# A change to a kernel

A Trainium2 kernel in Tile. Each change is traced through the code before it is run; then its result is given, and at the end why.

## The inputs

The reference program's inputs, by name, type and shape:

~~~text
x: float32 [8, 512, 256]
itok_B_0_7: int32 [8]
condB_tauraws: float32 [8]
cond_256: float32 [8, 64]
condB_bn2: float32 [8]
cond_1024: float32 [8, 256]
L0_cond_weight: float32 [8, 256, 256]
L0_cond_bias: float32 [8, 256]
L0_attn_Wq: float32 [256, 256]
L0_attn_Wk: float32 [256, 256]
L0_attn_Wv: float32 [256, 256]
L0_attn_Wo: float32 [256, 256]
L0_attn_G1: float32 [256, 16]
L0_attn_G2: float32 [16, 256]
L0_attn_gamma: float32 [256]
L0_attn_beta: float32 [256]
L0_attn_theta: float32 [16, 1, 16]
L0_cond2_tau_ctx: float32 []
L0_cond2_Wg: float32 [256, 512]
L0_cond2_bg: float32 [256]
L0_cond2_Wn1: float32 [64, 256]
L0_cond2_bn1: float32 [64]
L0_cond2_Wsoma: float32 [256, 256]
L0_cond2_bsoma: float32 [256]
L0_cond2_Wtemp: float32 [256, 256]
L0_cond2_btemp: float32 [256]
L0_cond2_Wout: float32 [256, 256]
L0_cond2_gamma: float32 [256]
L0_cond2_beta: float32 [256]
L0_ffn_w_gate: float32 [1024, 256]
L0_ffn_w_up: float32 [1024, 256]
L0_ffn_w_down: float32 [256, 1024]
~~~

## The kernel

This version passes the check below. Parts that the changes do not touch are left out, as marked.

~~~python
import math
from contextlib import ExitStack
import concourse.bass as bass
import concourse.tile as tile
from concourse import mybir
from concourse.masks import make_identity
from concourse._compat import with_exitstack
F32 = mybir.dt.float32
BF = mybir.dt.bfloat16
I32 = mybir.dt.int32
AF = mybir.ActivationFunctionType
ALU = mybir.AluOpType
AX = mybir.AxisListType
P = 128
EPS = 1e-5
MAGIC = 12582912.0
CH = 32
TWO_PI_1 = 6.28125
TWO_PI_2 = 0.001934051513671875
TWO_PI_3 = 1.2556659146e-06
INV_TWO_PI = 0.15915494309189535
HALF_PI = 1.5707963267948966
PI_BELOW = 3.1415925
class Clock:
    MATMULS = {"ptr": 0.069, "po": 0.028, "pg": 0.125, "pgt": 0.26, "pm": 0.26}
    TABLES = {AF.Gelu: 1, AF.Silu: 2, AF.Exp: 3, AF.Ln: 4, AF.Sin: 5}
    HOP = 0.08
    def __init__(self):
        self.at = {e: 0.0 for e in ("tensor", "vector", "scalar", "gpsimd", "sync", "queue")}
        self.gaps = {e: [] for e in ("vector", "scalar", "gpsimd", "sync")}
        self.used = {}
        self.free = {}
        self.table = 0
        self.tiling = None
        self.warm = 0.0
    def span(self, ap):
        (row, rows), *rest = ap.ap
        part, lo = divmod(ap.offset, row)
        return part, part + rows, lo, lo + sum(abs(step) * (n - 1) for step, n in rest) + 1
    def when(self, ap, last=0):
        p, q, lo, hi = self.span(ap)
        spans = self.used.get(ap.name, {})
        return max([v[last] for (a, b, c, d), v in spans.items() if a < q and p < b and c < hi and lo < d], default=0.0)
    def touch(self, ap, end, write):
        v = self.used.setdefault(ap.name, {}).setdefault(self.span(ap), [0.0, 0.0])
        if write:
            v[0] = max(v[0], end)
        v[1] = max(v[1], end)
    def left(self, ap):
        return max([v[1] for v in self.used.get(ap.name, {}).values()], default=0.0)
    def follow(self, new, old):
        self.free[new.name] = self.left(old)
    def cost(self, engine, op, out, ins, kw):
        size = lambda ap: math.prod(ap.shape[1:])
        n = max(size(ap) for ap in [out] + ins)
        if engine == "tensor":
            rows, cols, n = ins[0].shape[0], size(ins[0]), size(out)
            rows, cols = ((32, 64, 128)[(v > 32) + (v > 64)] for v in (rows, cols))
            cycles = (2 if op == "transpose" else 4) if ins[0].dtype == F32 else 1
            work = max(n * cycles / 2400.0 * rows * cols / (P * P), 0.034)
            work = self.MATMULS.get(out.name.split("_")[0], work)
            change = 0.1 if (rows, cols) != self.tiling else 0.0
            self.tiling = rows, cols
            return work + change
        if engine == "vector":
            if op in ("tensor_scalar", "tensor_copy", "memset"):
                return 0.17 + 0.00062 * n
            return (0.1 + 0.00217 * n) if op == "tensor_tensor_scan" else 0.13 + 0.00108 * n
        if engine == "scalar":
            func = kw.get("func", AF.Copy)
            table = self.TABLES.get(func, self.table)
            load = 1.3 if table != self.table else 0.0
            self.table = table
            return load + 0.165 + 0.0009 * n + (0.2 if "accum_out" in kw else 0.0)
        if op in ("tensor_tensor", "memset", "iota", "tensor_mul", "tensor_add", "tensor_copy"):
            return 0.42 + 0.17 * n if n < 8 else 0.16 + 0.0023 * n
        return 0.2 + 0.05 * n if n < 8 else 0.3
    def place(self, engine, start, work):
        gaps = self.gaps[engine]
        for i, (a, b) in enumerate(gaps):
            at = max(a, start)
            if at + work <= b:
                gaps[i : i + 1] = [g for g in ((a, at), (at + work, b)) if g[1] - g[0] > 0.1]
                return at + work
        at = max(start, self.at[engine])
        if at > self.at[engine] + 0.1:
            gaps.append((self.at[engine], at))
            del gaps[:-64]
        self.at[engine] = at + work
        return at + work
    def account(self, engine, op, args, kw):
        aps = [v for v in list(args) + list(kw.values()) if isinstance(v, bass.AP)]
        outs = [v for v in (args[0] if args else kw["out"], kw.get("accum_out")) if isinstance(v, bass.AP)]
        ins = [v for v in aps if not any(v is o for o in outs)]
        if op == "activation":
            kw = dict(kw, func=args[2])
        start = self.at[engine] if engine == "tensor" else 0.0
        on_chip = [v for v in ins if v.space != bass.MemoryType.DRAM]
        for v in on_chip:
            start = max(start, self.when(v) + self.HOP)
        for v in outs:
            if v.space != bass.MemoryType.DRAM:
                start = max(start, self.free.get(v.name, 0.0) + self.HOP)
                if engine != "tensor":
                    start = max(start, self.when(v, last=1) + self.HOP)
        if op == "dma_start":
            size = math.prod(outs[0].shape) * (4 if outs[0].dtype == F32 else 2)
            start = self.place(engine, start, 1.2 if "transpose" in kw else 0.05)
            self.at["queue"] = max(self.at["queue"], start) + size / 230e3
            end = max(self.at["queue"], start + 1.0) + 2.0
        else:
            work = self.cost(engine, op, outs[0], on_chip, kw)
            if engine == "tensor":
                idle = start - self.at[engine]
                if idle > 2.0:
                    self.warm = start + 3.5
                if start < self.warm:
                    work *= 2.0
                self.at[engine] = start + work
                end = start + work + 0.2
            else:
                end = self.place(engine, start, work)
        for v in on_chip:
            self.touch(v, end, False)
        for v in outs:
            if v.space != bass.MemoryType.DRAM:
                self.touch(v, end, True)
class Engine:
    def __init__(self, clock, name, engine):
        self.clock, self.name, self.engine = clock, name, engine
    def __getattr__(self, op):
        issue = getattr(self.engine, op)
        def on_the_clock(*args, **kw):
            made = issue(*args, **kw)
            if op != "value_load":
                self.clock.account(self.name, op, args, kw)
            return made
        return on_the_clock
class Pool:
    def __init__(self, clock, pool, bufs):
        self.clock, self.pool, self.bufs, self.last = clock, pool, bufs, {}
    def tile(self, shape, dtype, tag=None, name=None):
        made = self.pool.tile(shape, dtype, tag=tag or name, name=name)
        last = self.last.setdefault(tag or name, [])
        if len(last) == self.bufs:
            self.clock.follow(made, last.pop(0))
        last.append(made)
        return made
    def free(self, tag):
        last = self.last.get(tag, ())
        return self.clock.left(last[0]) if len(last) == self.bufs else 0.0
@with_exitstack
def adaln_attn_ffn_kernel(ctx: ExitStack, tc: tile.TileContext, a: dict, out: bass.AP):
    nc = tc.nc
    x = a["x"]
    B, T, C = x.shape
    NT = T // P
    KC = C // P
    NS = a["weightT"].shape[0]
    H, HD = 16, 16
    NG = 4
    D = a["blend"].shape[0]
    HN = a["wn1T"].shape[1]
    INNER = a["w_gateT"].shape[1]
    KI = INNER // P
    clock = Clock()
    engines = {n: Engine(clock, n, getattr(nc, n)) for n in ("tensor", "vector", "scalar", "gpsimd", "sync")}
    te, ve, ac, gp, sy = engines.values()
    def pool(name, bufs, **kw):
        return Pool(clock, ctx.enter_context(tc.tile_pool(name=name, bufs=bufs, **kw)), bufs)
    cp = pool("const", 1)
    ps = pool("ps", 4, space=bass.MemoryType.PSUM)
    ps_t = pool("ps_t", 1, space=bass.MemoryType.PSUM)
    p1, p2, p3, p4, p6 = (pool(f"p{n}", n) for n in (1, 2, 3, 4, 6))
    def bank(name, dtype=F32):
        return ps.tile([P, 512 if dtype == F32 else 1024], dtype, tag="ps", name=name)
    def four_banks(name):
        return ps_t.tile([P, 4, 512], F32, tag="ptr", name=name)
    def needs(*aps, banks=(ps, "ps"), when=lambda: True):
        def ready():
            return max([clock.when(v) for v in aps] + [banks[0].free(banks[1])]) if when() else None
        return ready
    def paced(*aps):
        return lambda: max([clock.when(v) for v in aps] + [clock.at["vector"] - 1.0])
    ident = cp.tile([P, P], F32, name="ident")
    make_identity(nc, ident)
    ident_bf = cp.tile([P, P], BF, name="ident_bf")
    ve.tensor_copy(ident_bf, ident)
    ones = cp.tile([P, P], F32, name="ones")
    ve.memset(ones, 1.0)
    minus_half = cp.tile([P, 1], F32, name="minus_half")
    ve.memset(minus_half, -0.5)
    causal = cp.tile([P, 64], F32, name="causal")
# ... lines 194 to 203 left out
    own = cp.tile([P, 2, 2, HD], F32, name="own")
# ... lines 205 to 207 left out
    sid_t = cp.tile([1, B], I32, name="sid_t")
    sy.dma_start(sid_t, a["sid"].rearrange("(o n) -> o n", o=1))
    def load_input(b):
        xs = p4.tile([P, NT, C], F32, tag="x", name=f"x_{b}")
        sy.dma_start(xs, x[b].rearrange("(t p) c -> p t c", p=P))
        sid = sy.value_load(sid_t[0:1, b : b + 1], min_val=0, max_val=NS - 1)
        wt = p1.tile([P, KC, C], F32, tag="wt", name=f"wt_{b}")
        sy.dma_start(
            wt,
            a["weightT"].rearrange("s (k p) o -> s p k o", p=P)[bass.ds(sid, 1)].rearrange("s p k o -> (s p) k o"),
        )
        bt = p2.tile([P, KC], F32, tag="bt", name=f"bt_{b}")
        sy.dma_start(bt, a["biasT"][bass.ds(sid, 1)].rearrange("s p k -> (s p) k"))
        return xs, wt, bt
    first_input = load_input(0)
    def load_w(name, src, eng=None):
        rows, cols = src.shape
        t = cp.tile([P, rows // P, cols], F32, name=name)
        (eng or sy).dma_start(t, src.rearrange("(k p) n -> p k n", p=P))
        return t
    def load_row(name, src):
        t = cp.tile([P, src.shape[0]], F32, name=name)
        sy.dma_start(t, src.partition_broadcast(P))
        return t
    theta_c = cp.tile([P, NG], F32, name="theta_c")
    ac.dma_start(theta_c, a["theta_c"])
    wkq = cp.tile([P, KC, 2, C], F32, name="wkq")
    for i, n in enumerate(("wk", "wq")):
        ac.dma_start(wkq[:, :, i, :], a[n].rearrange("(k p) n -> p k n", p=P))
    wv = load_w("wv", a["wv"], eng=ac)
    wo = load_w("wo", a["wo"])
    g1 = cp.tile([P, KC, 32], F32, name="g1")
    ve.memset(g1, 0.0)
    sy.dma_start(g1[:, :, :HD], a["g1"].rearrange("(k p) n -> p k n", p=P))
    g2 = cp.tile([64, C], F32, name="g2")
    ve.memset(g2, 0.0)
    for u in range(2):
        sy.dma_start(g2[32 * u : 32 * u + HD, :], a["g2"])
    gamma_a = load_row("gamma_a", a["gamma_a"])
    beta_a = load_row("beta_a", a["beta_a"])
    w = {}
    tau = p1.tile([P, D + 1], F32, tag="tau", name="tau")
    sy.dma_start(tau, a["taus"].partition_broadcast(P))
    blend = p1.tile([D, C], F32, tag="square", name="blend")
    sy.dma_start(blend, a["blend"])
    raws = {}
    def load_raw(n, *places):
        rows, cols = a[n].shape
        half = rows // P // 2
        raws[n] = [
            place.tile([P, half * cols], F32, tag=tag, name=f"{n}_raw_{s}") for s, (place, tag) in enumerate(places)
        ]
        for s, raw in enumerate(raws[n]):
            sy.dma_start(
                raw.rearrange("p (k n) -> p k n", k=half), a[n].rearrange("(s k p) n -> s p k n", p=P, s=2)[s]
            )
    load_raw("w_gateT", (p2, "h"), (p2, "h"))
    for n in ("wgT", "wn1T", "wsomaT"):
        w[n] = load_w(n, a[n])
    load_raw("w_upT", (p1, "cT"), (p1, "gated"))
    w["wn2"] = cp.tile([P, D], F32, name="wn2")
    w["bn1"] = cp.tile([P, 1], F32, name="bn1")
    for s in range(2):
        sy.dma_start(w["wn2"][HN * s : HN * (s + 1), :], a["wn2T"])
        sy.dma_start(w["bn1"][HN * s : HN * (s + 1), :], a["bn1"].rearrange("(p o) -> p o", o=1))
    w["bn2"] = load_row("bn2", a["bn2"])
    for n in ("bsoma", "btemp"):
        w[n] = cp.tile([P, KC], F32, name=n)
        sy.dma_start(w[n], a[n])
    w["bg"] = load_row("bg", a["bg"])
    load_raw("w_downT", (p1, "c2"), (p1, "og"))
    for n in ("wtempT", "woutT"):
        w[n] = load_w(n, a[n])
    for n in ("gamma_c", "beta_c"):
        w[n] = load_row(n, a[n])
    def chunk(t):
        return slice(t * P, (t + 1) * P)
    diag = p1.tile([P, NG, P], F32, tag="tgate", name="diag")
    for g in range(NG):
        ve.tensor_scalar(diag[:, g, :], ident, theta_c[:, g : g + 1], None, ALU.mult)
    theta = bank("theta")
    te.matmul(theta, ones, diag.rearrange("p g n -> p (g n)"), start=True, stop=True)
    posn = p1.tile([P, NT], F32, tag="posn", name="posn")
    gp.iota(posn, pattern=[[P, NT]], base=0, channel_multiplier=1, allow_small_or_imprecise_dtypes=True)
    half_pi = cp.tile([P, 1], F32, name="half_pi")
    ve.memset(half_pi, HALF_PI)
    ang = p1.tile([P, NT, H, HD], F32, tag="soma", name="ang")
    for t in range(NT):
        ve.tensor_scalar(
            ang[:, t],
            theta.rearrange("p (h e d) -> p h e d", e=2, d=HD)[:, :, 0, :],
            posn[:, t : t + 1],
            None,
            ALU.mult,
        )
    turns = p1.tile([P, NT, H, HD], F32, tag="x2T", name="turns")
    ve.tensor_scalar(turns, ang, INV_TWO_PI, MAGIC, ALU.mult, ALU.add)
    ve.tensor_scalar(turns, turns, -MAGIC, None, ALU.add)
    for part in (TWO_PI_1, TWO_PI_2, TWO_PI_3):
        ve.scalar_tensor_tensor(ang, turns, -part, ang, ALU.mult, ALU.add)
    ve.tensor_scalar(ang, ang, PI_BELOW, -PI_BELOW, ALU.min, ALU.max)
    ve.scalar_tensor_tensor(turns, ang, -1.0, ang, ALU.mult, ALU.max)
    cs = cp.tile([P, NT, NG * P], F32, name="cs")
    cs_by_head = cs.rearrange("p t (h e d) -> p (t h) e d", e=2, d=HD)
    ac.activation(cs_by_head[:, :, 1, :], ang.rearrange("p t h d -> p (t h) d"), AF.Sin)
    ac.activation(
        cs_by_head[:, :, 0, :], turns.rearrange("p t h d -> p (t h) d"), AF.Sin, bias=half_pi, scale=-1.0
    )
    vz_bufs = []
    for i in range(3):
        vz = cp.tile([P, 2, H // 2, 4, HD], F32, name=f"vz{i}")
        gp.memset(vz, 0.0)
        vz_bufs.append(vz)
    def layer_stats(src, mv_row):
        st = p3.tile([P, nc.vector.BN_STATS_DIM], F32, tag="bn", name="bn")
        ve.bn_stats(st, src)
        ve.bn_aggr(mv_row, st)
    def layer_rstd(mv, name):
        r = p2.tile([P, 2], F32, tag="rstd", name=name)
        gp.tensor_scalar(r, mv[:, :, 1], 4.0 * EPS, None, ALU.add)
        gp.tensor_tensor(r, r, minus_half.to_broadcast([P, 2]), ALU.pow)
        return r
    def attention(b, xs, wt, bt):
        xT = p1.tile([P, KC, T], F32, tag="xT", name=f"xT_{b}")
# ... lines 332 to 337 left out
        yT = p1.tile([P, KC, T], F32, tag="yT", name=f"yT_{b}")
        for o in range(KC):
# ... lines 340 to 342 left out
            ac.activation(yT[:, o, :], py, AF.Identity, bias=bt[:, o : o + 1])
        wt_free[0] = b + 1
        yield needs(yT)
        kTs, qTs, vzs, toks = {}, {}, {}, {}
        def project(t):
# ... lines 348 to 356 left out
            sg = p2.tile([P, 2, H, HD], F32, tag="sg", name=f"sg_{b}_{t}")
            ac.activation(sg.rearrange("p e h d -> p (e h d)"), pkq, AF.Silu)
            if u == 0:
                vzs[tp] = vz_bufs[(b * (NT // 2) + tp) % len(vz_bufs)]
                kTs[tp] = p2.tile([P, NG, 2 * P], F32, tag="kT", name=f"kT_{b}_{tp}")
                qTs[tp] = p2.tile([P, NG, 2 * P], F32, tag="qT", name=f"qT_{b}_{tp}")
            ac.copy(vzs[tp][:, u, :, 0:4:3, :], pv.rearrange("p (a e d) -> p a e d", e=2, d=HD))
            for i, n in enumerate("kq"):
                toks[t, i] = tok = p4.tile([P, NG * P], F32, tag="tok", name=f"{n}tok_{b}_{t}")
# ... lines 366 to 372 left out
        def turn(t, i):
            tp, u = divmod(t, 2)
            n, turned = (("k", kTs[tp]), ("q", qTs[tp]))[i]
            pt = bank(f"p{n}T_{b}_{t}")
            for g in range(NG):
                te.transpose(pt[:, chunk(g)], toks[t, i][:, chunk(g)], ident)
            ac.copy(turned[:, :, chunk(u)], pt.rearrange("p (g n) -> p g n", n=P))
        def states(t, tok):
# ... lines 381 to 393 left out
            for r in range(2):
                c = 2 * t + r
                if c:
                    sts[c] = p6.tile([P, NG, 2, 2 * HD], F32, tag="st", name=f"st_{b}_{c}")
# ... lines 398 to 404 left out
                new = p3.tile([P, P], F32, tag="total", name=f"total_{b}_{c}")
                src = pst[r].rearrange("p g f -> p (g f)")
                if c:
                    ve.tensor_add(new, src, total[0])
                else:
                    ve.tensor_copy(new, src)
                total[0] = new
        ets, aTs = {}, {}
        def energies(tp, hh):
# ... lines 414 to 423 left out
            for e in range(2):
                et = p4.tile([P, NG, 2, 64], F32, tag="et", name=f"et_{b}_{tp}_{2 * hh + e}")
# ... lines 426 to 431 left out
        def output(tp):
            qT, vz = qTs[tp], vzs[tp]
            po = [bank(f"po_{b}_{tp}_{r}")[:, :256].rearrange("p (h u n) -> p h u n", h=2, u=2) for r in range(2)]
            begun = set()
            def out(half, pair, u, r, *factors, last):
                q = 32 * pair
                te.matmul(po[r][q : q + 32, half, u, :], *factors, start=(r, q) not in begun, stop=last)
                begun.add((r, q))
            for u in range(2):
                for r in range(2):
# ... lines 442 to 448 left out
            for half in range(2):
                for u in range(2):
                    for e in range(2):
                        for turn in range(2):
                            for pair in range(4):
                                g, hh, r = 2 * half + pair // 2, pair % 2, (pair + turn) % 2
                                rows = slice(64 * r, 64 * (r + 1))
                                out(
# ... lines 457 to 461 left out
                                    ets[tp, hh, e][rows, g, u, :],
                                    last=half == 1 and u == 1 and e == 1,
                                )
            aTs[tp] = p2.tile([P, 2, 2 * P], F32, tag="aT", name=f"aT_{b}_{tp}")
            for r in range(2):
                ac.copy(aTs[tp].rearrange("p h (u r n) -> p h u r n", u=2, r=2)[:, :, :, r, :], po[r])
        def turned(t):
            yield needs(toks[t, 0])
            turn(t, 0)
            states(t, toks[t, 0])
            yield needs(toks[t, 1])
            turn(t, 1)
# ... lines 474 to 478 left out
        project(2)
        yield needs(toks[1, 0], when=lambda: tail[b - 1])
        yield from turned(1)
        yield needs(kTs[0], qTs[0])
# ... lines 483 to 487 left out
        energies(0, 1)
        yield needs(ets[0, 1, 1], sts[3], when=lambda: done[b - 1, "attention"])
        output(0)
        gp.tensor_add(xs, xs, beta_a.unsqueeze(1).to_broadcast([P, NT, C]))
# ... lines 492 to 504 left out
        g1T = p2.tile([64, T // 2], F32, tag="g1T", name=f"g1T_{b}")
# ... lines 506 to 516 left out
        for r in range(2):
            gate = p2.tile([P, 2, C], F32, tag="gate", name=f"gate_{b}_{r}")
            ac.activation(gate, pgts[r], AF.Tanh, scale=0.5)
            gates.append(gate)
        yield needs(kTs[1], qTs[1])
        energies(1, 1)
        og = p1.tile([P, NT, C], F32, tag="og", name=f"og_{b}")
        for tp in range(NT // 2):
# ... lines 525 to 536 left out
            mv = p2.tile([P, 2, 2], F32, tag="mv", name=f"mv_{b}_{t}")
            for u in range(2):
                ve.scalar_tensor_tensor(
                    og[:, t + u, :], gates[u][:, tp, :], 1.0, pw[:, u, :], ALU.add, ALU.mult
                )
                layer_stats(og[:, t + u, :], mv[:, u, :])
            rstd = layer_rstd(mv, f"rstd_a{b}_{t}")
            for u in range(2):
                ve.scalar_tensor_tensor(
                    og[:, t + u, :], og[:, t + u, :], mv[:, u, 0:1], gamma_a, ALU.subtract, ALU.mult
                )
                ve.scalar_tensor_tensor(
                    xs[:, t + u, :], og[:, t + u, :], rstd[:, u : u + 1], xs[:, t + u, :], ALU.mult, ALU.add
                )
        x2s[b] = xs
    def setup_cond2():
        ids = p1.tile([P, 1], I32, tag="ids", name="ids")
        gp.iota(ids, pattern=[[0, 1]], base=0, channel_multiplier=1)
        def of_ids(mask, scale, offset, name):
            part = p1.tile([P, 1], I32, tag="part", name=f"part_{name}")
            ve.tensor_scalar(part, ids, mask, None, ALU.bitwise_and)
            v = p1.tile([P, 1], F32, tag=name, name=name)
            ve.tensor_scalar(v, part, scale, offset, ALU.mult, ALU.add)
            return v
        place = of_ids(CH - 1, 1.0, 0.0, "place")
        left = of_ids(CH - 1, -1.0, float(CH - 1), "left")
        lag = p1.tile([P, CH], F32, tag="lag", name="lag")
        gp.iota(lag, pattern=[[1, CH]], base=0, channel_multiplier=0, allow_small_or_imprecise_dtypes=True)
        ve.tensor_scalar(lag, lag, place, None, ALU.subtract)
        within = p1.tile([P, CH], F32, tag="within", name="within")
        ve.tensor_scalar(within, lag, 0.0, None, ALU.is_ge)
        ve.tensor_scalar(lag, lag, 0.0, None, ALU.max)
        trace = of_ids(D - 1, 1.0, 0.0, "trace")
        end = of_ids(96, float(P // 32), float(CH), "end")
        half = of_ids(24, float(CH // D), 0.0, "half")
        ve.tensor_add(end, end, half)
        ve.tensor_scalar(half, half, float(P), float(2 * T), ALU.is_ge, ALU.mult)
        ve.tensor_add(end, end, half)
        own_trace = p1.tile([P, D], F32, tag="own_trace", name="own_trace")
        gp.iota(own_trace, pattern=[[1, D]], base=0, channel_multiplier=0, allow_small_or_imprecise_dtypes=True)
        ve.tensor_scalar(own_trace, own_trace, trace, None, ALU.is_equal)
        posn = p1.tile([P, T], F32, tag="tgate", name="posn")
# ... lines 579 to 584 left out
        )
        ve.tensor_scalar(posn, posn, end, None, ALU.subtract)
        behind = p1.tile([P, T], F32, tag="cq", name="behind")
        ve.tensor_scalar(behind, posn, 0.0, None, ALU.is_ge)
        ve.tensor_scalar(posn, posn, 0.0, 1.0, ALU.max, ALU.add)
        ve.tensor_scalar(w["btemp"], w["btemp"], 0.5, None, ALU.mult)
        w["tail"] = cp.tile([P, 4, D], F32, name="tail")
# ... lines 592 to 595 left out
        w["bw_c"] = cp.tile([P, KC, D], F32, name="bw_c")
        bw = w["bw_c"]
        red = p1.tile([P, KC], F32, tag="red", name="red")
        logits = ptb[:, : KC * D].rearrange("p (k d) -> p k d", d=D)
        ve.tensor_reduce(red, logits, AX.X, ALU.max)
        ve.tensor_sub(bw, logits, red.unsqueeze(2).to_broadcast([P, KC, D]))
        nsp = cp.tile([P, D + 1], F32, name="nsp")
        ve.scalar_tensor_tensor(nsp, tau, -1.0, tau, ALU.mult, ALU.max)
        ac.activation(nsp, nsp, AF.Exp, scale=-1.0)
        ac.activation(nsp, nsp, AF.Ln, bias=1.0)
        ve.scalar_tensor_tensor(nsp, tau, 0.0, nsp, ALU.max, ALU.add)
        ve.tensor_scalar(nsp, nsp, -1.0, None, ALU.mult)
        ve.tensor_mul(own_trace, own_trace, nsp[:, :D])
        nsp_r = p1.tile([P, 1], F32, tag="nsp_r", name="nsp_r")
        ve.tensor_reduce(nsp_r, own_trace, AX.X, ALU.add)
        tails = p1.tile([P, D], F32, tag="tails", name="tails")
# ... lines 612 to 614 left out
        w["alpha"] = cp.tile([P, 1], F32, name="alpha")
        ac.activation(w["alpha"], nsp[:, D : D + 1], AF.Exp)
        ac.activation(tails, tails, AF.Exp)
        w["reach"] = cp.tile([P, T], F32, name="reach")
        ac.activation(w["reach"], posn, AF.Exp, scale=nsp_r)
        w["decay"] = cp.tile([P, D, CH], F32, name="decay")
# ... lines 621 to 631 left out
        many = p1.tile([P, KC, P // D, D], F32, tag="ends", name="many")
        ve.tensor_copy(many, bw.unsqueeze(2).to_broadcast([P, KC, P // D, D]))
        w["bw_r"] = cp.tile([P, C], F32, name="bw_r")
# ... lines 635 to 640 left out
        means = p1.tile([P, KC], F32, tag="means", name="means")
# ... lines 642 to 645 left out
    def setup_ffn():
        w["wstep"] = cp.tile([P, 3], F32, name="wstep")
        for i, n in enumerate(("w_gateT", "w_upT", "w_downT")):
            rows, cols = a[n].shape
            half = rows // P // 2
            yield paced(*raws[n])
            sums = p2.tile([P, 2], F32, tag="sums", name=f"sums_{i}")
            for s, raw in enumerate(raws[n]):
                ve.tensor_reduce(sums[:, s : s + 1], raw, AX.X, ALU.add, apply_absolute_value=True)
            yield paced(sums)
            pt = four_banks(f"pwsum_{i}")[:, 0, :]
            for s in range(2):
                te.matmul(pt[:, :1], ones, sums[:, s : s + 1], start=s == 0, stop=s == 1)
            mean = w["wstep"][:, i : i + 1]
            ve.tensor_scalar(mean, pt[:, :1], 1.0 / (rows * cols), 1e-5, ALU.mult, ALU.max)
            inv = p2.tile([P, 1], F32, tag="winv", name=f"winv_{i}")
            ve.reciprocal(inv, mean)
            q = cp.tile([P, rows // P, cols], BF, name=n)
            w[n] = q
            for s, raw in enumerate(raws[n]):
                ve.tensor_scalar(raw, raw, inv, 1.0, ALU.mult, ALU.min)
                ve.tensor_scalar(raw, raw, -1.0, MAGIC, ALU.max, ALU.add)
                ve.tensor_scalar(
                    q[:, s * half : (s + 1) * half, :].rearrange("p k n -> p (k n)"), raw, -MAGIC, None, ALU.add
                )
                yield paced()
    def cond2(b):
        x2 = x2s[b]
        xT = p1.tile([P, KC, T], F32, tag="x2T", name=f"x2T_{b}")
        cT = p1.tile([P, KC, T], F32, tag="cT", name=f"cT_{b}")
# ... lines 676 to 694 left out
        h1 = p2.tile([P, T // 2], F32, tag="h1", name=f"h1_{b}")
        ac.activation(h1, ph, AF.Gelu, bias=w["bn1"])
        yield needs(xT)
        soma = p1.tile([P, KC, T], F32, tag="soma", name=f"soma_{b}")
        for o in range(KC):
            pso = bank(f"pso_{b}_{o}")
            for k in range(KC):
                te.matmul(pso, w["wsomaT"][:, k, chunk(o)], xT[:, k, :], start=k == 0, stop=k == KC - 1)
            ac.activation(soma[:, o, :], pso, AF.Gelu, bias=w["bsoma"][:, o : o + 1])
            yield needs(xT if o + 1 < KC else h1)
        mod = p2.tile([P, NT, D], F32, tag="mod", name=f"mod_{b}")
        pms = [bank(f"pm_{b}_{s}")[:, : 2 * D].rearrange("p (t d) -> p t d", t=2) for s in range(2)]
# ... lines 707 to 716 left out
        modt = p2.tile([P, NT, 4, D], F32, tag="modt", name=f"modt_{b}")
# ... lines 718 to 721 left out
        for d in range(0, D, 4):
            dm = p2.tile([P, NT, 4, CH], F32, tag="dm", name=f"dm_{b}_{d}")
# ... lines 724 to 727 left out
            )
            dms.append(dm)
        yield needs(cT)
        gated = p1.tile([P, NT, C], F32, tag="gated", name=f"gated_{b}")
        for t in range(0, NT, 2):
            pwg = bank(f"pwg_{b}_{t}").rearrange("p (t c) -> p t c", t=2)
            for u in range(2):
                for k in range(2 * KC):
                    src = xT if k < KC else cT
                    te.matmul(
                        pwg[:, u, :],
# ... lines 739 to 746 left out
            ve.scalar_tensor_tensor(gt, gt, 1.0, x2[:, t : t + 2, :], ALU.add, ALU.mult)
            yield needs(gated, modt) if t else needs(cT)
        ends = p1.tile([P, C], F32, tag="ends", name=f"ends_{b}")
        pc = bank(f"pc_{b}")[:, :C]
        for t in range(NT):
            te.matmul(
                pc[32 * t : 32 * (t + 1), :],
                modt[:, t].rearrange("p r d -> p (r d)"),
                gated[:, t, :],
                start=True,
                stop=True,
            )
        ve.tensor_mul(ends, pc, w["bw_r"])
        yield needs(ends)
        tempT = p1.tile([P, KC, T], F32, tag="cT", name=f"tempT_{b}")
        for k in range(KC):
            pr = bank(f"pr_{b}_{k}")
            te.matmul(pr, ends[:, chunk(k)], w["reach"], start=True, stop=True)
            ac.copy(tempT[:, k, :], pr)
        for d, dm in zip(range(0, D, 4), dms):
            for k in range(KC):
                yield needs(dm, banks=(ps_t, "ptr"))
                ptr = four_banks(f"ptr_{b}_{k}_{d}").rearrange("p r (e t n) -> p r e t n", e=4, t=NT)
                for t in range(NT):
                    for r in range(4):
                        rows = slice(CH * r, CH * (r + 1))
                        te.matmul(
                            ptr[:, r, :, t, :], gated[rows, t, chunk(k)], dm[rows, t], start=True, stop=True
                        )
                acc = tempT[:, k, :].rearrange("p (r m) -> p r m", r=4)
                for e in range(4):
                    ve.scalar_tensor_tensor(
                        acc,
                        ptr[:, :, e].rearrange("p r t n -> p r (t n)"),
                        w["bw_c"][:, k, d + e : d + e + 1],
                        acc,
                        ALU.mult,
                        ALU.add,
                    )
        for o in range(KC):
            yield needs(tempT)
            pgt = bank(f"ptg_{b}_{o}")
            for k in range(KC):
                te.matmul(
                    pgt,
                    w["wtempT"][:, k, chunk(o)],
                    tempT[:, k, :].rearrange("p (r t n) -> p t r n", r=4, n=CH),
                    start=k == 0,
                    stop=k == KC - 1,
                )
            gate = p1.tile([P, T], F32, tag="tgate", name=f"tgate_{b}_{o}")
            ac.activation(gate, pgt, AF.Tanh, bias=w["btemp"][:, o : o + 1], scale=0.5)
            ve.scalar_tensor_tensor(soma[:, o, :], gate, 1.0, soma[:, o, :], ALU.add, ALU.mult)
        yield needs(soma, when=lambda: done[0, "setup_ffn"] and begun[b - 1, "ffn"])
        c2 = p1.tile([P, NT, C], F32, tag="c2", name=f"c2_{b}")
        cq = p1.tile([P, NT, C], BF, tag="cq", name=f"cq_{b}")
        cqT = p2.tile([P, NT, KC, P], BF, tag="cqT", name=f"cqT_{b}")
        amax = p2.tile([P, NT], F32, tag="amax", name=f"amax_{b}")
        steps = p2.tile([P, 2, NT], F32, tag="steps", name=f"steps_{b}")
        for t in range(0, NT, 2):
            two = slice(t, t + 2)
            if t:
                yield needs(soma)
            pw = bank(f"pwo_{b}_{t}").rearrange("p (t c) -> p t c", t=2)
            squares = p2.tile([P, 2], F32, tag="squares", name=f"squares_{b}_{t}")
            for u in range(2):
                for k in range(KC):
                    te.matmul(
                        pw[:, u, :], soma[:, k, chunk(t + u)], w["woutT"][:, k, :], start=k == 0, stop=k == KC - 1
                    )
                square = p1.tile([P, C], F32, tag="square", name=f"square_{b}_{t + u}")
                ac.activation(square, pw[:, u, :], AF.Square, accum_out=squares[:, u : u + 1])
            ve.tensor_mul(c2[:, two, :], pw, w["gamma_c"].unsqueeze(1).to_broadcast([P, 2, C]))
            rstd = p2.tile([P, 2], F32, tag="rstd_c", name=f"rstd_{b}_{t}")
            gp.tensor_scalar(rstd, squares, 1.0 / C, 4.0 * EPS, ALU.mult, ALU.add)
            gp.tensor_tensor(rstd, rstd, minus_half.to_broadcast([P, 2]), ALU.pow)
            for u in range(2):
                ve.scalar_tensor_tensor(
                    c2[:, t + u, :], c2[:, t + u, :], rstd[:, u : u + 1], w["beta_c"], ALU.mult, ALU.add
                )
            ve.tensor_reduce(amax[:, two], c2[:, two, :], AX.X, ALU.max, apply_absolute_value=True)
            inv = act_scales(amax[:, two], [P, 2], f"c_inv_{b}_{t}")
            ve.tensor_mul(
                steps[:, :, two],
                amax[:, two].unsqueeze(1).to_broadcast([P, 2, 2]),
                w["wstep"][:, :2].unsqueeze(2).to_broadcast([P, 2, 2]),
            )
            for u in range(2):
                ve.tensor_scalar(
                    c2[:, t + u, :], c2[:, t + u, :], inv[:, u : u + 1], MAGIC, ALU.mult, ALU.add
                )
            ve.tensor_scalar(cq[:, two, :], c2[:, two, :], -MAGIC, None, ALU.add)
            sy.dma_start(
                cqT[:, two].rearrange("p t k n -> p (t k) n"), cq[:, two, :].rearrange("p t c -> p (t c)"), transpose=True
            )
        cqs[b] = cqT, steps
    def act_scales(amax, shape, name):
        ve.tensor_scalar(amax, amax, 1e-5, 1.0 / 127.0, ALU.max, ALU.mult)
        inv = p2.tile(shape, F32, tag="inv" + name[0], name=name)
        ve.reciprocal(inv, amax)
        return inv
    def ffn(b):
        x2, (cqT, steps) = x2s[b], cqs[b]
        begun[b, "ffn"] = True
        hqs = {}
        def inner(t):
            h = p2.tile([P, INNER], F32, tag="h", name=f"h_{b}_{t}")
            yield needs(cqT[:, t], banks=(ps_t, "ptr"))
            pgu = four_banks(f"pgu_{b}_{t}").rearrange("p (n j) m -> p n (j m)", n=2)
            for i, n in enumerate(("w_gateT", "w_upT")):
                for j in range(0, INNER, 512):
                    for k in range(KC):
                        te.matmul(
                            pgu[:, i, j : j + 512],
                            cqT[:, t, k, :],
                            w[n][:, k, j : j + 512],
                            start=k == 0,
                            stop=k == KC - 1,
                        )
            sig = p1.tile([P, INNER], F32, tag="sig", name=f"sig_{b}_{t}")
            ac.activation(sig, pgu[:, 0], AF.Silu, scale=steps[:, 0, t : t + 1])
            ve.scalar_tensor_tensor(h, pgu[:, 1], steps[:, 1, t : t + 1], sig, ALU.mult, ALU.mult)
            hmax = p2.tile([P, 1], F32, tag="hmax", name=f"hmax_{b}_{t}")
            ve.tensor_reduce(hmax, h, AX.X, ALU.max, apply_absolute_value=True)
            hinv = act_scales(hmax, [P, 1], f"h_inv_{b}_{t}")
            hstep = p2.tile([P, 1], F32, tag="hstep", name=f"hstep_{b}_{t}")
            ve.tensor_scalar(hstep, hmax, w["wstep"][:, 2:3], None, ALU.mult)
            ve.tensor_scalar(h, h, hinv, MAGIC, ALU.mult, ALU.add)
            hq = p2.tile([P, INNER], BF, tag="hq", name=f"hq_{b}_{t}")
            ve.tensor_scalar(hq, h, -MAGIC, None, ALU.add)
            hqT = p2.tile([P, KI, P], BF, tag="hqT", name=f"hqT_{b}_{t}")
            sy.dma_start(hqT, hq, transpose=True)
            hqs[t] = hqT, hstep
        yield from inner(0)
        for t in range(NT):
            if t + 1 < NT:
                yield from inner(t + 1)
            hqT, hstep = hqs.pop(t)
            yield needs(hqT)
            pd = bank(f"pd_{b}_{t}")[:, :C]
            for k in range(KI):
                te.matmul(pd, hqT[:, k, :], w["w_downT"][:, k, :], start=k == 0, stop=k == KI - 1)
            res = p2.tile([P, C], F32, tag="res", name=f"res_{b}_{t}")
            ve.scalar_tensor_tensor(res, pd, hstep, x2[:, t, :], ALU.mult, ALU.add)
            sy.dma_start(out[b, chunk(t), :], res)
    x2s, cqs = {}, {}
    loaded = {0: first_input}
    wt_free = [0]
    head, tail, begun, done = {}, {}, {}, {}
    for b in range(-1, B):
        head[b] = tail[b] = b < 0
        for what in ("attention", "cond2", "ffn"):
            begun[b, what] = done[b, what] = b < 0
    done[0, "setup_cond2"] = done[0, "setup_ffn"] = False
    running = {}
    following = {"load": 1, "attention": 0, "cond2": 0, "ffn": 0}
    def start(rank, b, what, parts, ready):
        running[rank] = [ready, b, what, parts]
    start((0, 0), 0, "setup_cond2", setup_cond2(), paced(blend, tau))
    start((0, 1), 0, "setup_ffn", setup_ffn(), paced())
    while True:
        b = following["load"]
        if b < B and wt_free[0] >= b and (b < 4 or done[b - 4, "ffn"]):
            loaded[b] = load_input(b)
            following["load"] += 1
        b = following["attention"]
        if b < B and b in loaded and head[b - 1]:
            start((3, b), b, "attention", attention(b, *loaded[b]), needs(loaded[b][0]))
            following["attention"] += 1
        b = following["cond2"]
        if b < B and done[b, "attention"] and done[b - 1, "cond2"] and done[0, "setup_cond2"]:
            start((2, b), b, "cond2", cond2(b), needs(x2s[b]))
            following["cond2"] += 1
        b = following["ffn"]
        if b < B and done[b, "cond2"] and done[b - 1, "ffn"]:
            start((1, b), b, "ffn", ffn(b), lambda: 0.0)
            following["ffn"] += 1
        if not running:
            break
        now = clock.at["tensor"]
        ready = {r: v for r, v in ((r, running[r][0]()) for r in running) if v is not None}
        ripe = [r for r in ready if ready[r] <= now]
        rank = min(ripe) if ripe else min(ready, key=ready.get)
        _, b, what, parts = running[rank]
        at = next(parts, None)
        if at is None:
            done[b, what] = True
            del running[rank]
        else:
            running[rank][0] = at
def kernel(**inputs):
    import numpy as np
    import concourse.bacc as bacc
    from concourse.bass_utils import run_bass_kernel_spmd
    i = {k: np.asarray(v) for k, v in inputs.items()}
    L = "L0_"
    blocks = lambda v: v.reshape(*v.shape[:-1], -1, P).swapaxes(-1, -2)
    theta = i[L + "attn_theta"].reshape(4, 4, 1, 16)
    theta = np.broadcast_to(theta, (4, 4, 2, 16)).reshape(4, P).T
    laid = {
        "x": i["x"],
        "sid": i["itok_B_0_7"],
        "weightT": i[L + "cond_weight"].transpose(0, 2, 1),
        "biasT": blocks(i[L + "cond_bias"]),
        "wq": i[L + "attn_Wq"],
        "wk": i[L + "attn_Wk"],
        "wv": i[L + "attn_Wv"],
        "wo": i[L + "attn_Wo"],
        "g1": i[L + "attn_G1"],
        "g2": i[L + "attn_G2"],
        "gamma_a": i[L + "attn_gamma"],
        "beta_a": i[L + "attn_beta"],
        "theta_c": theta,
        "taus": np.concatenate([i["condB_tauraws"], i[L + "cond2_tau_ctx"].reshape(1)]),
        "wgT": i[L + "cond2_Wg"].T,
        "bg": i[L + "cond2_bg"],
        "wn1T": i[L + "cond2_Wn1"].T,
        "bn1": i[L + "cond2_bn1"],
        "wn2T": i["cond_256"].T,
        "bn2": i["condB_bn2"],
        "blend": i["cond_1024"],
        "wsomaT": i[L + "cond2_Wsoma"].T,
        "bsoma": blocks(i[L + "cond2_bsoma"]),
        "wtempT": i[L + "cond2_Wtemp"].T,
        "btemp": blocks(i[L + "cond2_btemp"]),
        "woutT": i[L + "cond2_Wout"].T,
        "gamma_c": i[L + "cond2_gamma"],
        "beta_c": i[L + "cond2_beta"],
        "w_gateT": i[L + "ffn_w_gate"].T,
        "w_upT": i[L + "ffn_w_up"].T,
        "w_downT": i[L + "ffn_w_down"].T,
    }
    nc = bacc.Bacc("TRN2", target_bir_lowering=False, num_devices=1)
    arrays, aps = {}, {}
    for name, v in laid.items():
        v = np.ascontiguousarray(v)
        arrays[f"in_{name}_dram"] = v
        aps[name] = nc.dram_tensor(f"in_{name}_dram", v.shape, mybir.dt.from_np(v.dtype), kind="ExternalInput").ap()
    shape = i["x"].shape
    out = nc.dram_tensor("out_0_dram", shape, F32, kind="ExternalOutput").ap()
    with tile.TileContext(nc) as tc:
        adaln_attn_ffn_kernel(tc, aps, out)
    r = run_bass_kernel_spmd(nc, [arrays], core_ids=[0])
    return r.results[0]["out_0_dram"]
~~~

## The check

Each version is built for the chip and then run in the instruction-level simulator with its race detector on. The run must end, and the outputs must be finite and agree with the reference within bounds. A version can fail by a data race, a semaphore race, a deadlock, NaN or inf, wrong values, a read of memory that it has not written, or a refusal by the build. The simulator fills memory that was never written with NaN and refuses most reads of bytes that still belong to an earlier tile. Tile gives a tile its slot at its first write; tiles of one tag take their slots in the order in which the code first writes them, while other ready work may be reordered; a deadlock over slots is found when the kernel is built. The race detector takes semaphore waits and drains, with what follows from them, as order. Queue order serves between TensorE's matmuls and transposes, except in the row-tile case below; on another engine it does not order a compute instruction's write after an earlier compute instruction's read, whatever the distance. It also counts as data races, when nothing orders them, two engines on one PSUM bank and 32-partition quadrant, reads included; two matmuls from different row tiles of one tiling mode into one bank and quadrant; and two Pool instructions in which different Q7 cores both read or both write the same 16 partitions, the cores being counted from each operand's start partition. A wait on an engine's compute instruction covers its earlier compute instructions. Most reads of SBUF or PSUM bytes last written under another tensor's name are refused, padding included.

## Change 1, to the kernel above

~~~diff
--- before.py
+++ after.py
@@ -30,6 +30,7 @@
         self.gaps = {e: [] for e in ("vector", "scalar", "gpsimd", "sync")}
         self.used = {}
         self.free = {}
+        self.plan = {e: [] for e in ("tensor", "vector", "scalar", "gpsimd", "sync")}
         self.table = 0
         self.tiling = None
         self.warm = 0.0
@@ -88,7 +89,7 @@
             del gaps[:-64]
         self.at[engine] = at + work
         return at + work
-    def account(self, engine, op, args, kw):
+    def account(self, engine, op, args, kw, made):
         aps = [v for v in list(args) + list(kw.values()) if isinstance(v, bass.AP)]
         outs = [v for v in (args[0] if args else kw["out"], kw.get("accum_out")) if isinstance(v, bass.AP)]
         ins = [v for v in aps if not any(v is o for o in outs)]
@@ -105,7 +106,8 @@
                     start = max(start, self.when(v, last=1) + self.HOP)
         if op == "dma_start":
             size = math.prod(outs[0].shape) * (4 if outs[0].dtype == F32 else 2)
-            start = self.place(engine, start, 1.2 if "transpose" in kw else 0.05)
+            work = 1.2 if "transpose" in kw else 0.05
+            start = self.place(engine, start, work)
             self.at["queue"] = max(self.at["queue"], start) + size / 230e3
             end = max(self.at["queue"], start + 1.0) + 2.0
         else:
@@ -119,12 +121,20 @@
                 self.at[engine] = start + work
                 end = start + work + 0.2
             else:
-                end = self.place(engine, start, work)
+                start = end = self.place(engine, start, work)
+        self.plan[engine].append(((start if op == "dma_start" or engine != "tensor" else end), made.ins))
         for v in on_chip:
             self.touch(v, end, False)
         for v in outs:
             if v.space != bass.MemoryType.DRAM:
                 self.touch(v, end, True)
+    def keep(self, tc):
+        info = mybir.DependencyInfo(mybir.DependencyClass.NoSync, mybir.DependencyReason.SCHED_ONLY)
+        for engine in ("tensor", "vector", "scalar", "gpsimd"):
+            plan = self.plan[engine]
+            order = [made for _, made in sorted(plan, key=lambda v: v[0])]
+            for before, after in zip(order, order[1:]):
+                tc.add_manual_dep(after, before.name, info, reason="order of issue")
 class Engine:
     def __init__(self, clock, name, engine):
         self.clock, self.name, self.engine = clock, name, engine
@@ -133,7 +143,7 @@
         def on_the_clock(*args, **kw):
             made = issue(*args, **kw)
             if op != "value_load":
-                self.clock.account(self.name, op, args, kw)
+                self.clock.account(self.name, op, args, kw, made)
             return made
         return on_the_clock
 class Pool:
@@ -934,6 +944,7 @@
             del running[rank]
         else:
             running[rank][0] = at
+    clock.keep(tc)
 def kernel(**inputs):
     import numpy as np
     import concourse.bacc as bacc
~~~

### Trace

1. The diff, hunk by hunk.
- Hunk 1: `self.plan`, one Python list per engine. No tile, bank or tag.
- Hunk 2: `account` gains the argument `made`.
- Hunk 3: the DMA cost is named `work`, with the same values 1.2 and 0.05.
- Hunk 4: `start = end = self.place(...)`. Each instruction is appended to `plan` with a key. The new `keep` sorts the plans of tensor, vector, scalar and gpsimd and chains neighbours with `tc.add_manual_dep(after, before.name, info, ...)`, class `NoSync`, reason `SCHED_ONLY`.
- Hunk 5: `made` is passed to `account`.
- Hunk 6: `clock.keep(tc)` after the scheduling loop.
No instruction, shape, pool, tag or index changes. Only ordering edges are added.

2. Does the program order change? `start` is not used after its reassignment in the non-tensor branch except as the key, and `end` is the same value as before. The clock state evolves identically, so the generators emit the same instructions in the same order. SBUF and PSUM totals stay.

3. Which way do the edges point? In `for before, after in zip(order, order[1:])` the call passes `after` as the instruction and `before.name` as the name. Read as "this instruction depends on that name", the edge holds `after` behind `before`. The parameter names `from_inst` and `to_inst.name` also allow the opposite reading, which would reverse every chain and cycle at once against data dependencies such as `ve.tensor_scalar(turns, ang, ...)` followed by `ve.tensor_scalar(turns, turns, -MAGIC, ...)`. The steps below take the first reading; the second leads to a cycle as well.

4. The tensor key is `end = start + work + 0.2`, with `start` beginning at `self.at[engine]`, and `self.at[engine] = start + work`. It rises with every instruction, so the tensor chain is program order.

5. Vector, scalar and gpsimd keys come from `place`, which fills gaps: `if at + work <= b: ... return at + work`. A later instruction can therefore get a smaller key than an earlier one, and the chain puts it first. The chain is acyclic only if every dependency Tile enforces also runs forward in clock time.

6. Are reads after writes forward? `start = max(start, self.when(v) + self.HOP)` for every on-chip input. A reader's key exceeds the writer's recorded `end`. For DMAs the key is the issue end while `touch` records `max(self.at["queue"], start + 1.0) + 2.0`, which is later still. Scalar pointers such as `bias=bt[:, o : o + 1]` are in `kw.values()` and count as inputs. Closed by that line, provided names are unique and `span` is right.

7. Are overwrites forward? For non-tensor engines `self.when(v, last=1)` covers earlier reads and writes of overlapping spans. `span` is a bounding range, hence conservative. For tensor that line is skipped, and only `self.free` applies. A matmul that rewrites a PSUM tile already read by another engine would be modelled too early; none of the printed loops does this, since `pw[:, u, :]` is written for u = 0, read by `ac.activation(square, pw[:, u, :], ...)`, then u = 1 is written to other columns.

8. That same loop raises the bank question. `pw` is one bank of 512 fp32, u = 0 in columns 0..255 and u = 1 in 256..511. Tile serializes two engines on one bank of a tensor, which the Trainium skill's page "PSUM — Partial Sum Buffer" makes necessary: any two engines in one bank and quadrant collide, reads included, whatever the columns. So Tile adds edges the clock lacks: Square(u=0) before the matmuls of u = 1, and Square(u=1) before `ve.tensor_mul(c2[:, two, :], pw, ...)`. The clock lets the vector read start at the matmul's end plus 0.08, whether or not Square(u=1) has its place yet.

9. Can this close a cycle? Let A be Square(u=1) on scalar and V the multiply on vector, with the hidden edge A before V. If scalar is modelled busy, key(A) exceeds key(V). A cycle then needs a scalar instruction A2 chained before A that depends on a vector instruction V2 chained after V. Example of the shape: `steps` feeding `AF.Silu`. If A2 was emitted earlier than A, its V2 was emitted earlier too, yet V may fill a vector gap ahead of V2. The order V, V2, A2, A fits in clock time whenever scalar lags by about a microsecond, as a table load of 1.3 causes. The same hidden edge exists in `inner`: `ac.activation(sig, pgu[:, 0], ...)` and the vector read of `pgu[:, 1]` are already ordered through `sig`, so that one is safe. Whether the keys fall this way depends on the whole timeline, which cannot be formed by hand.

10. Slots. `follow` sets `self.free[new.name] = self.left(old)` at the `tile()` call, not at the first write. Users of the old tile emitted after that call are not counted. Also `touch` never raises `free`. Tile releases a slot only after all accessors of the old tile. Cases: `hqT` in `p2`, trips t = 0, 1 are allocated, then `pd_0` reads `hqT_0` before `inner(2)` allocates, so the count holds. For `bank`, four slots are shared among up to three interleaved generators, and `pst`, `pgts`, `pms`, `po` are allocated in pairs; a bank held across a `yield` while four others are allocated would have late readers unseen by `free`.

11. Names are reused: `name="bn"` for every `st` in `layer_stats`, and `posn` under two tags. Whether `ap.name` is made unique is not printed. If it is shared the clock is only more conservative.

12. First-write order within a tag. Tile first writes tiles of one tag in code order. The clock has no such rule: a new tile waits only for the tile `bufs` back. With `p3` tags `total`, `bn`, `p4` tags `et`, `tok`, and `p2` tags `rstd`, `hmax`, `mv`, `sg`, tile n+1 can be gap-filled ahead of tile n on the same engine when its inputs are ready sooner. The chain then orders write n+1 before write n while slot order demands n before n+1: a direct two-edge cycle. Most such tags follow a data chain in rising time, but one inversion among thousands of instructions suffices. The writers of `et`, `tok`, `st` are partly left out.

13. Uncounted instructions. `make_identity(nc, ident)` bypasses the clock, so `when(ident)` is 0; its instructions are outside the chains and have no predecessors that depend on them. The sync queue is not chained, but its DMAs carry hidden waits: `sy.value_load` is unaccounted and reads only `sid_t`. Harmless.

14. Races. `NoSync` edges add queue order and remove no data dependency, so Tile still emits semaphore waits for the recorded accesses. A new edge between a pair that already has a data edge could in principle interact with it; the printed lines do not show that. `made.ins` and `SCHED_ONLY` are builder names that the Trainium skill does not cover.

15. Weighing. Values, space and operands are unchanged, so NaN, wrong values and unwritten reads are unlikely. The new total orders come from a clock that ignores bank serialization between engines (step 8), counts slot release only up to the `tile()` call (step 10) and allows same-tag first writes to invert (step 12). Any one disagreement becomes a cycle, which the build would find while scheduling. A refusal of the call itself ranks second, a race third. No single inversion is proven from the printed lines, so a pass remains possible, but the forecast is a deadlock found at build.

Verdict before the run: it deadlocks (chance of passing: 27 in 100).

### Result

The version deadlocked.

~~~text
DeadlockException: Deadlock detected!
Tile x_4_2892 (needed by I-2893, InstDMACopy from kernel.py::144) is waiting for a slot of tag 'x' of pool 'p4' (bufs=4); all of that tag's slots are held by x_0_101, x_1_235, x_2_1010, x_3_1951.
Tile og_0_855 (needed by I-862, InstTensorScalarPtr from kernel.py::144) is waiting for a slot of tag 'og' of pool 'p1' (bufs=1); all of that tag's slots are held by w_downT_raw_1_169.
Tile wt_3_1962 (needed by I-1963, InstDMACopy from kernel.py::144) is waiting for a slot of tag 'wt' of pool 'p1' (bufs=1); all of that tag's slots are held by wt_2_1021.
If the tiles on a line above must be live at the same time, raise bufs= for their tag or give some of them another tag.
  line 998, in kernel: with tile.TileContext(nc) as tc:
~~~

## Trying a fix

Step 10 found it: `follow` misses users emitted later. `og_0_855`, wanted by I-862, is chained ahead of `setup_ffn` work on `w_downT_raw_1_169`, holder of the one `og` slot. `keep` must walk complete slot lifetimes, with steps 8 and 12's bank and first-write orders.

~~~diff
--- before.py
+++ after.py
@@ -31,5 +31,6 @@
         self.used = {}
         self.free = {}
-        self.plan = {e: [] for e in ("tensor", "vector", "scalar", "gpsimd", "sync")}
+        self.plan = []
+        self.home = {}
         self.table = 0
         self.tiling = None
@@ -123,5 +124,7 @@
             else:
                 start = end = self.place(engine, start, work)
-        self.plan[engine].append(((start if op == "dma_start" or engine != "tensor" else end), made.ins))
+        held = [(v.name, v.space == bass.MemoryType.PSUM) for v in on_chip]
+        held += [(v.name, True) for v in outs if v.space != bass.MemoryType.DRAM]
+        self.plan.append((end if engine == "tensor" else start, engine, made.ins, held))
         for v in on_chip:
             self.touch(v, end, False)
@@ -131,9 +134,56 @@
     def keep(self, tc):
         info = mybir.DependencyInfo(mybir.DependencyClass.NoSync, mybir.DependencyReason.SCHED_ONLY)
-        for engine in ("tensor", "vector", "scalar", "gpsimd"):
-            plan = self.plan[engine]
-            order = [made for _, made in sorted(plan, key=lambda v: v[0])]
-            for before, after in zip(order, order[1:]):
-                tc.add_manual_dep(after, before.name, info, reason="order of issue")
+        home = lambda name: self.home.get(name, (name, 1))
+        written, readers, uses, takes, turns = {}, {}, {}, {}, {}
+        count, later = [], [[] for _ in self.plan]
+        for i, (_, _, _, held) in enumerate(self.plan):
+            deps = set()
+            for name, write in held:
+                if name not in uses:
+                    uses[name] = set()
+                    takes.setdefault(i, []).append(name)
+                    turns.setdefault(home(name)[0], []).append(name)
+                uses[name].add(i)
+                deps |= written.get(name, set())
+                if write:
+                    deps |= readers.get(name, set())
+            for name, write in held:
+                if write:
+                    written[name], readers[name] = {i}, set()
+                else:
+                    readers.setdefault(name, set()).add(i)
+            count.append(len(deps))
+            for j in deps:
+                later[j].append(i)
+        left = {name: len(users) for name, users in uses.items()}
+        live = {tag: 0 for tag in turns}
+        def fits(i):
+            for name in takes.get(i, ()):
+                tag, bufs = home(name)
+                if turns[tag][0] != name or live[tag] >= bufs:
+                    return False
+            return True
+        ready = {i for i, n in enumerate(count) if n == 0}
+        last = {}
+        while ready:
+            i = min(filter(fits, ready), key=lambda i: (self.plan[i][0], i))
+            ready.remove(i)
+            _, engine, made, held = self.plan[i]
+            for name in takes.get(i, ()):
+                tag = home(name)[0]
+                turns[tag].pop(0)
+                live[tag] += 1
+            for name in {name for name, _ in held}:
+                left[name] -= 1
+                if left[name] == 0:
+                    live[home(name)[0]] -= 1
+            for j in later[i]:
+                count[j] -= 1
+                if count[j] == 0:
+                    ready.add(j)
+            if engine != "sync":
+                if engine in last:
+                    tc.add_manual_dep(made, last[engine].name, info, reason="order of issue")
+                last[engine] = made
 class Engine:
     def __init__(self, clock, name, engine):
@@ -152,4 +202,5 @@
     def tile(self, shape, dtype, tag=None, name=None):
         made = self.pool.tile(shape, dtype, tag=tag or name, name=name)
+        self.clock.home[made.name] = ((id(self), tag or name), self.bufs)
         last = self.last.setdefault(tag or name, [])
         if len(last) == self.bufs:
~~~

The walk takes the smallest clock key whose data, first-write turn and slot are ready, so `og_0` waits for every user of `w_downT_raw_1`. One feasible global order supplies all chains, which cannot contradict it. SBUF and PSUM totals stay. Remaining risks are tile names that do not match, an instruction that the clock does not account, an empty `min`, and a `NoSync` edge that weakens a recorded data dependency. A pass is more likely than not. Chance of passing: 66 in 100.

The patched version passed the check.

The run confirms that an order respecting slot lifetimes builds and passes (not run on a chip). The patch cures the fault and keeps one chain per compute engine. It gives up the clock's exact order where a slot, a bank or a first-write turn forbids it. "`keep` must walk complete slot lifetimes" is too strong: a `done[0, "setup_ffn"]` gate before `og` is another possible place, which was not run. The bank and first-write parts were not tested alone.

## Why change 1 failed

The rule, from message and code: a forced order cannot put a tile's first write before the last use of the tile whose slot it needs. Before the change nothing pinned the vector order, so Tile could run the readers in `setup_ffn` first, though they were emitted later. The Trainium skill's page "PSUM — Partial Sum Buffer" gives VectorE a strict FIFO queue.

On a chip. The build stops while the instructions are being ordered, so no program exists and nothing reaches a chip.

The trace in hindsight. Step 10 held the mechanism but tested `hqT` and `bank` and not the `load_raw` tags, so the `og` cycle went unnamed.

False: step 10, "up to three interleaved generators": `attention` starts on `head[b - 1]`, so two can overlap beside `cond2` and `ffn`, making four. Step 5, "acyclic only if", and step 15, "Any one disagreement becomes a cycle": an edge between two engines that runs backward in clock time closes a cycle only with a path back, as step 9's own account shows. Step 9, "The same hidden edge exists in `inner`": `four_banks` gives `pgu[:, 0]` the first two banks and `pgu[:, 1]` the other two, so these reads share no bank.

The patched version keeps the direction of the edges and the builder names, so its pass settles step 3 (edges point forward) and shows that the names of step 14 are accepted. It says nothing on whether the omissions of steps 8 and 12 alone would have closed a cycle, since its walk respects both orders. The cycle in step 9 was a guessed timeline; step 12 rested in part on left-out writers.

To carry over. When a change pins each engine's issue order from a model, list every tag with more tiles than slots, those that setup tiles share with later tiles included. Whenever all slots of such a tag are taken, check that the last use of one of the holders can come before the next tile's first write, even where that use is emitted later.
